# A change to a kernel

A Trainium2 kernel in raw Bass. Each change is traced through the code before it is run; then its result is given, and at the end why.

## The inputs

From the reference program:

~~~python
kernel_name = 'mk_conv_attn_hybrid_d2_conv_nchw128_r4_3943ef'
~~~

The reference program's inputs, by name, type and shape:

~~~text
x: float32 [16, 32, 16, 16]
L0_conv_weight_comp: float32 [32, 169]
L0_conv_kpe: float32 [1, 1, 51, 51]
L1_attn_Wq: float32 [32, 32]
L1_attn_bq: float32 [32]
L1_attn_Wk: float32 [32, 32]
L1_attn_bk: float32 [32]
L1_attn_Wv: float32 [32, 32]
L1_attn_bv: float32 [32]
L1_attn_Wo: float32 [32, 32]
L1_attn_bo: float32 [32]
L1_attn_Ws: float32 [32, 1]
L1_attn_bs: float32 [1]
L1_ffn_ffn_w1: float32 [33, 19, 32, 128]
L1_ffn_ffn_b1: float32 [33, 19, 128]
L1_ffn_ffn_w2: float32 [33, 19, 128, 32]
L1_ffn_ffn_b2: float32 [33, 19, 32]
L1_ffn_wq: float32 [33, 19, 32, 32]
L1_ffn_wk: float32 [33, 19, 32, 32]
L1_ffn_wv: float32 [33, 19, 32, 32]
L1_ffn_wo: float32 [33, 19, 32, 32]
L1_ffn_attn_mask: bool [33, 19]
L1_ffn_ffn_mask: bool [33, 19]
~~~

## The kernel

This version passes the check below. Parts that the changes do not touch are left out, as marked.

~~~python
import numpy as np
import concourse.bass as bass
from concourse import mybir
from contextlib import ExitStack
F32 = mybir.dt.float32
BF16 = mybir.dt.bfloat16
I32 = mybir.dt.int32
U32 = mybir.dt.uint32
U8 = mybir.dt.uint8
U16 = mybir.dt.uint16
ALU = mybir.AluOpType
ACT = mybir.ActivationFunctionType
AX = mybir.AxisListType
P = 128
B, C, HW = 16, 32, 16
S = HW * HW
NH = S // P
NG = B * C // P
GB = B // NG
KS = 51
R = KS // 2
YH = P // HW
# ... lines 23 to 26 left out
NOPS, NSTEPS, HID = 19, 33, 128
SCALE = float(np.float32(1.0 / np.sqrt(C)))
# ... lines 29 to 44 left out
def constants():
    ident = np.eye(P, dtype=np.float32)
# ... lines 47 to 53 left out
    rows = np.arange(P)
# ... lines 55 to 61 left out
    rank = np.tile(NOPS - np.arange(NOPS, dtype=np.float32), (P, 1))
# ... lines 63 to 84 left out
def build(nc, d):
    with ExitStack() as ctx:
        def sb(name, shape, dt=F32):
            return ctx.enter_context(nc.sbuf_tensor(name, shape, dt))
        def sem(name):
            return ctx.enter_context(nc.semaphore(name))
# ... lines 91 to 93 left out
        at = [0]
# ... lines 95 to 98 left out
        ident = part(constf, P)
# ... lines 100 to 104 left out
        rank = part(constf, NOPS)[0:1, :]
        at[0] = 0
        identb = part(constb, P).bitcast(BF16)
# ... lines 108 to 110 left out
        onesb = sb("onesb", [B, P], BF16)
# ... lines 112 to 131 left out
        xc = sb("xc", [P, NH, B, C])
# ... lines 133 to 139 left out
        xt = sb("xt", [P, NG, S])
        kt = sb("kt", [P, NG, S])
        yT = sb("yT", [P, NG, S])
        hT = sb("hT", [P, NG, S])
        outT = sb("outT", [P, NG, S])
        qz = sb("qz", [P, B, S])
        v = sb("v", [P, NH, B, C])
        NPB, NTB = 3, 2 * GB
        prob = [sb(f"prob{i}", [P, NH, S]) for i in range(NPB)]
        relu = big[:, 0:GB * NG * S].rearrange("p (q g s) -> p q g s", q=GB, g=NG)
        probT = [big[:, (GB * NG + NH * i) * S:(GB * NG + NH * (i + 1)) * S].rearrange("p (h s) -> p h s", h=NH)
                 for i in range(NTB)]
        nmax = sb("nmax", [P, B, NH])
        esum = sb("esum", [P, B, NH])
        einv = sb("einv", [P, B, NH])
        negm = sb("negm", [P, NH, S], BF16)
# ... lines 156 to 159 left out
        wvl, wor, bvc = wl2[:, 0:GB * C], wl2[:, GB * C:GB * C + C], wl2[:, GB * C + C:GB * C + C + 1]
        bqs = sb("bqs", [P, 1])
        bdq = sb("bdq", [P, NG * C])
        bdk = sb("bdk", [P, NG * C])
        bdv = sb("bdv", [P, NG * C])
        bda = sb("bda", [P, NG * C])
# ... lines 166 to 175 left out
        spk = sb("spk", [B, S], BF16)
# ... lines 177 to 185 left out
        row = sb("row", [1, C])
        top = sb("top", [1, 1])
        hit = sb("hit", [1, NOPS])
        opi = sb("opi", [1, 1], I32)
        wa = sb("wa", [C, 2 * GB * C + 2 * C])
        w1r = sb("w1r", [P, HID])
        wf = sb("wf", [HID, C + 2])
        w1z = sb("w1z", [P, GB, HID])
        wfs = sb("wfs", [HID, C + 2])
        w2s, b1s, b2s = wfs[:, 0:C], wfs[:, C:C + 1], wfs[:, C + 1:C + 2]
        tabd = nc.dram_tensor("step_table", [NOPS, NSTEPS + 1], I32)
        bank = [ctx.enter_context(nc.psum_tensor(f"bank{i}", [P, 512], F32)) for i in range(8)]
        s_xrev, s_xin, s_cb, s_cf, s_mask, s_w81, s_kpe, s_wl1, s_wl2, s_tabl = (sem(n) for n in (
            "reversed_x_loaded", "x_loaded", "constb_loaded", "constf_loaded", "mask_loaded", "w81_loaded", "kpe_loaded",
            "attn_weights_loaded", "attn_value_weights_loaded", "step_masks_loaded"))
        s_tabi, s_tabmove = sem("step_table_ready"), sem("step_table_moved")
        s_wA, s_wF, s_out = sem("step_attn_weights_loaded"), sem("step_ffn_weights_loaded"), sem("out_stored")
        s_dve = sem("dve_chain")
        s_zero, s_w81p = sem("pool_constants_written"), sem("w81_parts_ready")
        s_gb, s_ga = sem("table_b_in_psum"), sem("table_a_in_psum")
        s_gcopy = [sem("table_a_banks_copied"), sem("table_b_banks_copied")]
        s_mean, s_xc, s_sq, s_vh, s_vhs, s_vp, s_std, s_rstd = (sem(n) for n in (
            "mean_in_psum", "x_centred", "x_squared", "half_vars_in_psum", "half_vars_copied", "vars_in_psum",
            "deviation_ready", "rstd_ready"))
        s_conv, s_convA, s_convD = sem("conv_in_psum"), sem("conv_scaled_by_act"), sem("conv_scaled_by_dve")
        s_lnc, s_lns, s_lnv, s_lnd, s_ln = (sem(n) for n in (
            "half_centred", "half_squared", "variance_ready", "ln_deviation_ready", "half_normed"))
        s_bd, s_bdv, s_bvo, s_spk, s_negm, s_vb = (sem(n) for n in (
            "block_weights_ready", "value_weights_ready", "value_bias_ready", "spikes_ready", "mask_ready", "v_bias_added"))
        s_t2 = sem("residual_after_attention_ready")
        s_task, s_da, s_dd = sem("task_in_psum"), sem("task_drained_by_act"), sem("task_drained_by_dve")
# ... lines 217 to 236 stand in the diff
        K_CUR = K_PRE + NG
        K_Q = K_CUR + 3
        K_V = K_Q + 2 * NG
        K_CNT = K_V + NG
        K_ATT = K_CNT + 1
        K_YTOK = K_ATT + len(ATTY)
        K_H0 = K_YTOK + len(YTOK)
        STATIC = TOEP + CONVT + PRE + ATTY + YTOK + H0
        assert K_H0 + len(H0) == len(STATIC) and K_ATT == len(TOEP + CONVT + PRE)
        LATT = LPRE + ATTY
        HORDER = [("H", 0), ("H", 1), ("H", 2), ("H", 3), ("H", 4), ("H", 5), ("Z", 0), ("Z", 1), ("H", 6), ("H", 7),
                  ("Z", 2), ("Z", 3)]
        assert len(HORDER) == len(FF)
        def count(who, owners):
# ... lines 251 to 264 stand in the diff
                    wait(pe, s_dd, self.d, 0)
            def filled(self, eng, k):
                wait(eng, s_task, self.at, k + 1)
            def drained(self, eng, k):
                wait(eng, s_da, self.a, count("A", self.owners[:k]))
                wait(eng, s_dd, self.d, count("D", self.owners[:k]))
        st = Tasks(STATIC)
        def rep(ap, n):
            p, m = ap.shape
            return ap.unsqueeze(1).broadcast_to([p, n, m])
        def flat(ap):
            names = "abcd"[:len(ap.shape) - 1]
            return ap.rearrange(f"p {' '.join(names)} -> p ({' '.join(names)})")
        @block.sync
        def _(sp):
# ... lines 280 to 293 left out
            sp.dma_start(flat(maskc[:, :, :]), d["maskc"]).then_inc(s_mask, 16)
# ... lines 295 to 304 left out
            sp.wait_ge(s_op, 1)
# ... lines 306 to 308 left out
            with sp.While(lambda: sp.snap(reg_code) < NONE):
# ... lines 310 to 316 left out
                sp.dma_start(wa[:, :], d["wa"][bass.ds(n, 1), :, :].rearrange("o p n -> (o p) n")).then_inc(s_wA, 16)
# ... lines 318 to 324 left out
                sp.wait_ge(s_op, r)
# ... lines 326 to 348 left out
        def _(pool):
            nc.gpsimd.memset(ones256[:, :], 1.0 / S).then_inc(s_zero, 1)
            nc.gpsimd.memset(eps[:, :], 1e-5).then_inc(s_zero, 1)
            nc.gpsimd.memset(onesb[:, :], 1.0).then_inc(s_zero, 1)
            nc.gpsimd.memset(dsum[:, :], 0.0).then_inc(s_zero, 1)
            nc.gpsimd.memset(qz[:, :, :], 0.0).then_inc(s_zero, 1)
            nc.gpsimd.memset(w1z[:, :, :], 0.0).then_inc(s_zero, 1)
            pool.wait_ge(s_bvo, 1)
            for g in range(NG):
                wait(pool, s_da, 0, count("A", STATIC[:K_V + g + 1]))
                for h in range(NH):
                    vg = v[:, h, g * GB:(g + 1) * GB, :]
                    nc.gpsimd.tensor_tensor(vg, vg, rep(bvo[:, :], GB), ALU.add).then_inc(s_vb, 1)
# ... lines 362 to 368 left out
            pool.wait_ge(s_op, 1)
            pool.reg_load(reg_op, opi[0:1, 0:1])
            op = pool.snap(reg_op, min_val=0, max_val=NOPS - 1)
            pool.reg_load(reg_code, tab[0:1, bass.ds(op * (NSTEPS + 1) + NSTEPS, 1)])
            with pool.While(lambda: pool.snap(reg_code) < NONE):
                pool.reg_alu(reg_step, reg_code, 2, ALU.logical_shift_right)
                pool.reg_alu(reg_kind, reg_code, 3, ALU.bitwise_and)
                b = pool.snap(reg_step, min_val=0, max_val=NSTEPS - 1)
                kind = pool.snap(reg_kind)
                nc.gpsimd.memset(seen[:, :], 0.0).then_inc(s_seen, 1)
                with pool.If(kind >= 2):
                    attention_pool(pool, reg_att)
                r = pool.snap(reg_r) + 1
                pool.wait_ge(s_op, r)
                pool.reg_alu(reg_r, reg_r, 1, ALU.add)
# ... lines 384 to 398 stand in the diff
                if b >= 2:
                    wait(pe, s_PT, base, b - 1)
                for jh in range(NH):
                    for ih in range(NH):
                        mm = pe.transpose(bank[2 + b % 2][:, jh * S + ih * P:jh * S + (ih + 1) * P],
                                          prob[b % NPB][:, ih, jh * P:(jh + 1) * P], ident)
                mm.then_inc(s_T, 1)
            def weigh(g):
                t.fill_wait(pe, k0 + g)
                wait(pe, s_PT, base, GB * (g + 1))
                for jh in range(NH):
                    for q in range(GB):
                        b = g * GB + q
# ... lines 412 to 422 stand in the diff
            weigh(NG - 1)
        @block.tensor
        def _(pe):
            pe.wait_ge(s_cb, 16)
            pe.wait_ge(s_w81p, 1)
            cexp = colexp.rearrange("k (t b s) -> k t (b s)", t=2, s=8)
            def table(tb, x, out):
                return pe.matmul(out[:, (x % 5) * 3 * C:(x % 5 + 1) * 3 * C], cexp[:, tb, (HW - 1 - x) * 8:(2 * HW - 1 - x) * 8],
                                 flat(w81p[:, :, :]), start=True, stop=True)
            for x in range(HW):
                mm = table(1, x, bank[4 + x // 5])
            mm.then_inc(s_gb, 1)
            pe.wait_ge(s_zero, 3)
            pe.wait_ge(s_xrev, 16)
            for h in range(NH):
                mm = pe.matmul(bank[1][:, :], ones256[:, :], flat(xrev[:, h, :, :]), start=(h == 0), stop=(h == NH - 1))
            mm.then_inc(s_mean, 1)
            for x in range(HW):
                if x == HW - 1:
                    pe.wait_ge(s_xc, NH)
                mm = table(0, x, bank[(2, 3, 0, 1)[x // 5]])
            mm.then_inc(s_ga, 1)
            for e in range(NE):
# ... lines 446 to 449 left out
                if e == 12:
                    pe.wait_ge(s_sq, 2)
                    for cg in range(CG):
                        mm = pe.matmul(bank[2][:, cg:cg + 1], flat(sqc[:, cg * GB:(cg + 1) * GB, :, :]), ones256[:, 0:1],
                                       start=True, stop=True)
                    mm.then_inc(s_vh, 1)
# ... lines 456 to 459 left out
                st.fill_wait(pe, e)
                a0 = YH - e + HW - 1
                for i in range(3):
                    mm = pe.matmul(st.bank(e)[:, :], rowsel[:, a0 * HW:(a0 + YH) * HW],
                                   flat(gtab[:, 1 if e < YH else 0, i, :, :]), start=(i == 0), stop=(i == 2))
                mm.then_inc(s_task, 1)
            st.drained(pe, K_CONVT)
            pe.wait_ge(s_std, 1)
            for j in range(CG // 2):
                for cg in (2 * j, 2 * j + 1):
                    for hi in range(NH):
                        for q in range(GB):
                            c = cg * GB + q
                            if hi == 0:
                                left, rows = flat(xcc[:, c, :, :]), NH * B
                            else:
                                left, rows = xcc[:, c, 1, :], B
                            mm = pe.matmul(bank[j][q * 32:q * 32 + rows, (cg % 2) * S:(cg % 2 + 1) * S], left,
                                           flat(toep[:, c, (1 - hi) * YH:(3 - hi) * YH, :]), start=(hi == 0), stop=(hi == 1),
                                           tile_position=(0, q * 32))
                mm.then_inc(s_conv, 1)
            for h in range(NH):
                st.fill_wait(pe, K_CONVT + h)
                for cg in range(CG):
                    if cg % 2 == 0:
                        pe.wait_ge(s_convA if cg % 4 == 0 else s_convD, cg // 4 + 1)
                    mm = pe.matmul(st.bank(K_CONVT + h)[:, cg * GB * B:(cg + 1) * GB * B], convr[:, cg, h * P:(h + 1) * P], pick,
                                   start=True, stop=True)
                mm.then_inc(s_task, 1)
            def transposed(t, k, src, g):
                t.fill_wait(pe, k)
# ... lines 491 to 499 stand in the diff
                    mm = pe.matmul(t.bank(k)[:, h * P:(h + 1) * P], src[:, g, h * P:(h + 1) * P], w, start=True, stop=True)
                mm.then_inc(s_task, 1)
            pe.wait_ge(s_ln, NH)
            for g in range(NG):
                transposed(st, K_PRE + g, xh, g)
            pe.wait_ge(s_bd, 1)
            st.drained(pe, K_CUR)
            st.fill_wait(pe, K_CUR)
            for g in range(NG):
# ... lines 509 to 526 stand in the diff
            for h in range(NH):
                st.fill_wait(pe, K_YTOK + h)
                for g in range(NG):
                    mm = pe.transpose(st.bank(K_YTOK + h)[:, g * P:(g + 1) * P], yT[:, g, h * P:(h + 1) * P], ident)
                mm.then_inc(s_task, 1)
            pe.wait_ge(s_t2, 1)
            for g in range(NG):
                transposed(st, K_H0 + g, tok, g)
# ... lines 535 to 546 stand in the diff
            reg_code, reg_op, reg_step, reg_kind, reg_r = (
                pe.alloc_register("pe_" + n) for n in ("code", "op", "step", "kind", "round"))
            pe.reg_mov(reg_r, 1)
            pe.wait_ge(s_tabmove, 32)
            pe.wait_ge(s_op, 1)
            pe.reg_load(reg_op, opi[0:1, 0:1])
            op = pe.snap(reg_op, min_val=0, max_val=NOPS - 1)
            pe.reg_load(reg_code, tab[0:1, bass.ds(op * (NSTEPS + 1) + NSTEPS, 1)])
            with pe.While(lambda: pe.snap(reg_code) < NONE):
                pe.reg_alu(reg_step, reg_code, 2, ALU.logical_shift_right)
                pe.reg_alu(reg_kind, reg_code, 3, ALU.bitwise_and)
                b = pe.snap(reg_step, min_val=0, max_val=NSTEPS - 1)
                kind = pe.snap(reg_kind)
                r = pe.snap(reg_r)
# ... lines 561 to 594 stand in the diff
                            t.drained(pe, max(i for i in hid if HORDER[i][1] // GB == n // 2) + 1)
                            for q in range(GB):
# ... lines 597 to 603 stand in the diff
                r = pe.snap(reg_r) + 1
                pe.wait_ge(s_op, r)
                pe.reg_alu(reg_r, reg_r, 1, ALU.add)
                pe.reg_load(reg_op, opi[0:1, 0:1])
                op = pe.snap(reg_op, min_val=0, max_val=NOPS - 1)
                pe.reg_load(reg_code, tab[0:1, bass.ds(op * (NSTEPS + 1) + (NSTEPS - 1) - b, 1)])
        def attention_act(act, base, t, k0, dst):
            def drain(g):
                t.filled(act, k0 + g)
                nc.scalar.activation(dst[:, g, :], t.bank(k0 + g)[:, 0:S], ACT.Copy).then_inc(s_da, 1)
            for b in range(B):
                wait(act, s_nm, base, b + 1)
# ... lines 616 to 622 stand in the diff
                    drain((b - 6) // GB)
            drain(NG - 1)
        @block.scalar
        def _(act):
            def copy_table(t, i, src):
                n = min(5, HW - 5 * i)
                nc.scalar.activation(gtab[:, t, :, :, 5 * i:5 * i + n].rearrange("p t c x -> p x (t c)"),
                                     src[:, 0:n * 3 * C].rearrange("p (x n) -> p x n", x=n), ACT.Copy).then_inc(s_gcopy[t], 1)
            def ln_act(n):
                for h in range(NH):
                    act.wait_ge(s_lnc, NH * n + h + 1)
                    nc.scalar.activation(sq[:, h, :, :], xc[:, h, :, :], ACT.Square).then_inc(s_lns, 1)
                act.wait_ge(s_lnv, NH * (n + 1))
                nc.scalar.activation(dev[:, :], var[:, :], ACT.Sqrt, bias=eps[:, :], scale=1.0 / C).then_inc(s_lnd, 1)
# ... lines 637 to 643 left out
            for i in range(2):
                cs = slice(i * C // 2, (i + 1) * C // 2)
                nc.scalar.activation(flat(sqc[:, cs, :, :]), flat(xcc[:, cs, :, :]), ACT.Square).then_inc(s_sq, 1)
            act.wait_ge(s_vh, 1)
            nc.scalar.activation(vhalf[:, :], bank[2][:, 0:CG], ACT.Copy).then_inc(s_vhs, 1)
# ... lines 649 to 652 left out
            for j in range(0, CG // 2, 2):
                act.wait_ge(s_conv, j + 1)
                for cg in (2 * j, 2 * j + 1):
                    cp = nc.scalar.activation(convr[:, cg, :], bank[j][:, (cg % 2) * S:(cg % 2 + 1) * S], ACT.Copy,
                                              scale=rstd[:, cg:cg + 1])
                cp.then_inc(s_convA, 1)
            ln_act(0)
            def copy(t, k, dst, src):
                t.filled(act, k)
                nc.scalar.activation(dst, src, ACT.Copy).then_inc(s_da, 1)
# ... lines 663 to 666 left out
            nc.scalar.activation(cur[:, :], st.bank(K_CUR)[0:B, 0:S], ACT.Identity, bias=bsr[0:B, :]).then_inc(s_da, 1)
            act.wait_ge(s_zero, 6)
            act.wait_ge(s_bd, 1)
            for g in range(NG):
                k = K_Q + g
                st.filled(act, k)
                for q in range(GB):
                    rows = slice(q * C, (q + 1) * C)
                    cp = nc.scalar.activation(qz[rows, g * GB + q, :], st.bank(k)[rows, 0:S], ACT.Identity,
                                              bias=bqs[rows, :], scale=SCALE)
                cp.then_inc(s_da, 1)
            for g in range(NG):
                k = K_Q + NG + g
                st.filled(act, k)
                nc.scalar.activation(kt[:, g, :], st.bank(k)[:, 0:S], ACT.Identity, bias=bkr).then_inc(s_da, 1)
            def copy_values(t, k, g):
                t.filled(act, k)
                nc.scalar.activation(v[:, :, g * GB:(g + 1) * GB, :].rearrange("p h b c -> p h (b c)"),
                                     t.bank(k)[:, 0:S].rearrange("p (h n) -> p h n", h=NH), ACT.Copy).then_inc(s_da, 1)
# ... lines 686 to 699 left out
            reg_code, reg_op, reg_step, reg_kind, reg_r = (
                act.alloc_register("act_" + n) for n in ("code", "op", "step", "kind", "round"))
            act.reg_mov(reg_r, 1)
            act.wait_ge(s_tabmove, 32)
            act.wait_ge(s_op, 1)
            act.reg_load(reg_op, opi[0:1, 0:1])
            op = act.snap(reg_op, min_val=0, max_val=NOPS - 1)
            act.reg_load(reg_code, tab[0:1, bass.ds(op * (NSTEPS + 1) + NSTEPS, 1)])
            with act.While(lambda: act.snap(reg_code) < NONE):
                act.reg_alu(reg_step, reg_code, 2, ALU.logical_shift_right)
                act.reg_alu(reg_kind, reg_code, 3, ALU.bitwise_and)
                b = act.snap(reg_step, min_val=0, max_val=NSTEPS - 1)
                kind = act.snap(reg_kind)
                r = act.snap(reg_r)
                with act.If(kind >= 2):
# ... lines 715 to 727 stand in the diff
                with act.If(kind != 2):
                    t = Tasks(FF, act.snap(reg_task))
                    act.wait_ge(s_w1z, r)
                    for k, (what, n) in enumerate(HORDER):
                        if FF[k] == "A":
                            t.filled(act, k)
                            if what == "H":
                                gp, q = divmod(n, GB)
                                nc.scalar.activation(relu[:, q, 2 * gp:2 * gp + 2, :],
                                                     t.bank(k)[:, :].rearrange("p (g s) -> p g s", g=2),
                                                     ACT.Relu, bias=b1s).then_inc(s_da, 1)
                            else:
                                nc.scalar.activation(hT[:, n, :], t.bank(k)[:, 0:S], ACT.Identity, bias=b2s).then_inc(s_da, 1)
                    act.reg_alu(reg_task, reg_task, len(FF), ALU.add)
                r = act.snap(reg_r) + 1
                act.wait_ge(s_op, r)
# ... lines 744 to 748 left out
        def _(dve):
            chain = {"base": 0, "n": 0}
            def link(ins):
                chain["n"] += 1
                ins.then_inc(s_dve, 1)
                dve.wait_ge(s_dve, chain["base"] + chain["n"])
# ... lines 755 to 776 left out
            for e in range(NE):
                st.filled(dve, e)
                nc.vector.tensor_tensor(toep[:, :, e, :], st.bank(e)[:, :].rearrange("p (c x) -> p c x", x=HW),
                                        rep(toepk[:, e, :], C), ALU.add).then_inc(s_dd, 1)
# ... lines 781 to 790 left out
            nc.vector.tensor_scalar(flat(wsb[:, :, :]), colsel, wsr, None, ALU.mult).then_inc(s_bd, 1)
            dve.wait_ge(s_tabl, 16)
            nc.vector.memset(tabf[:, 0:1], float(NONE))
            link(nc.vector.tensor_copy(maskf[:, :, :], masks8[:, :, :]))
            nc.vector.tensor_tensor(anyf[:, :], maskf[:, 0, :], maskf[:, 1, :], ALU.max)
            link(nc.vector.scalar_tensor_tensor(code[:, :], maskf[:, 0, :], 2.0, maskf[:, 1, :], ALU.mult, ALU.add))
            link(nc.vector.tensor_tensor(code[:, :], code[:, :], stepcode, ALU.add))
            link(nc.vector.tensor_tensor(code[:, :], code[:, :], anyf[:, :], ALU.mult))
            link(nc.vector.tensor_scalar(codem[:, :], code[:, :], float(NONE), None, ALU.add))
            link(nc.vector.tensor_tensor_scan(tabf[:, 1:NSTEPS + 1], codem[:, :], codem[:, :], float(NONE), ALU.min, ALU.min))
            nc.vector.tensor_copy(tabi[:, :], tabf[:, :]).then_inc(s_tabi, 1)
            for j in range(1, CG // 2, 2):
                dve.wait_ge(s_conv, j + 1)
                for cg in (2 * j, 2 * j + 1):
# ... lines 805 to 810 stand in the diff
                    residual(h)
                    link(nc.vector.tensor_reduce(mu[:, hb], tok[:, h, :, :], AX.X, ALU.add))
# ... lines 813 to 818 stand in the diff
                dve.wait_ge(s_lnd, n + 1)
                link(nc.vector.reciprocal(inv[:, :], dev[:, :]))
                for h in range(NH):
                    nc.vector.tensor_tensor(xh[:, h, :, :], xc[:, h, :, :],
                                            inv[:, h * B:(h + 1) * B].unsqueeze(2).broadcast_to([P, B, C]), ALU.mult).then_inc(s_ln, 1)
            dve.wait_ge(s_xin, 16)
            def conv_residual(h):
                st.filled(dve, K_CONVT + h)
                nc.vector.tensor_tensor(tok[:, h, :, :], xin[:, h, :, :],
                                        st.bank(K_CONVT + h)[:, :].rearrange("p (c b) -> p b c", b=B), ALU.add).then_inc(s_dd, 1)
                wait(dve, s_dd, 0, count("D", STATIC[:K_CONVT + h + 1]))
            layernorm(0, conv_residual)
            def drain_half(t, k, dst):
                for g in range(1, NG, 2):
                    t.filled(dve, k + g)
                    nc.vector.tensor_copy(dst[:, g, :], t.bank(k + g)[:, 0:S]).then_inc(s_dd, 1)
            def block_diagonal(dst, src, scale):
                return nc.vector.scalar_tensor_tensor(dst[:, :], src, scale, blk, ALU.mult, ALU.mult)
            drain_half(st, K_PRE, xt)
# ... lines 838 to 840 left out
            nc.vector.tensor_tensor(bdv[:, :], st.bank(K_CUR + 1)[:, 0:P], blk, ALU.mult).then_inc(s_bdv, 1)
            dve.wait_ge(s_bdv, 1)
            nc.vector.memset(spm[:, 0:1], 0.0).then_inc(s_dd, 1)
            st.filled(dve, K_CUR + 2)
            nc.vector.tensor_copy(bvo[:, :], st.bank(K_CUR + 2)[:, 0:C]).then_inc(s_bvo, 1)
            dve.wait_ge(s_bvo, 1)
            nc.vector.memset(spm[:, 0:1], 0.0).then_inc(s_dd, 1)
            wait(dve, s_da, 0, count("A", STATIC[:K_CUR + 1]))
# ... lines 849 to 862 left out
            with dve.If(dve.snap(reg_u) != 0):
                with dve.Fori(0, LIF_BLOCKS) as _i:
                    with dve.If(dve.snap(reg_u) != 0):
                        chain["base"], chain["n"] = dve.snap(reg_c), 0
                        sweeps()
                        dve.reg_alu(reg_c, reg_c, chain["n"], ALU.add)
                        dve.reg_load(reg_u, unsettled[0:1, 0:1])
            chain["base"], chain["n"] = dve.snap(reg_c), 0
            nc.vector.tensor_scalar(spk[:, :], mem[:, :], 1.0, None, ALU.is_ge).then_inc(s_spk, 1)
            nc.vector.tensor_tensor(tokb[:, :, :, :].rearrange("p h b c -> p (h b) c"),
                                    tok[:, :, :, :].rearrange("p h b c -> p (h b) c"), rep(bor, NH * B), ALU.add)
            st.filled(dve, K_CNT)
            link(nc.vector.tensor_scalar(spm[:, :], st.bank(K_CNT)[:, 0:S], 0.5, NEG, ALU.is_lt, ALU.mult))
            dve.wait_ge(s_mask, 16)
            nc.vector.tensor_tensor(negm[:, :, :], maskc[:, :, :], rep(spm[:, :], NH), ALU.add).then_inc(s_negm, 1)
            nc.vector.memset(mu[:, 0:1], 0.0).then_inc(s_dd, 1)
# ... lines 879 to 885 stand in the diff
                        m = nc.vector.tensor_scalar(nmax[:, b, :], nmax[:, b, :], -FLOOR, None, ALU.min)
                    m.then_inc(s_nm, 1)
                def invert(b):
                    wait(dve, s_P, base, b + 1)
                    if masked:
                        link(nc.vector.tensor_scalar(esum[:, b, :], esum[:, b, :], 1e-30, None, ALU.max))
                    nc.vector.reciprocal(einv[:, b, :], esum[:, b, :]).then_inc(s_ri, 1)
# ... lines 893 to 906 stand in the diff
                st.filled(dve, K_YTOK + h)
                nc.vector.tensor_tensor(flat(tok[:, h, :, :]), flat(tokb[:, h, :, :]), st.bank(K_YTOK + h)[:, :],
                                        ALU.add).then_inc(s_dd, 1)
                wait(dve, s_dd, 0, count("D", STATIC[:K_YTOK + h + 1]))
                if h == NH - 1:
# ... lines 912 to 930 stand in the diff
            reg_code, reg_op, reg_step, reg_kind, reg_r = (
                dve.alloc_register("dve_" + n) for n in ("code", "op", "step", "kind", "round"))
            dve.reg_mov(reg_r, 1)
            dve.wait_ge(s_tabmove, 32)
            dve.wait_ge(s_op, 1)
            dve.reg_load(reg_op, opi[0:1, 0:1])
            op = dve.snap(reg_op, min_val=0, max_val=NOPS - 1)
            dve.reg_load(reg_code, tab[0:1, bass.ds(op * (NSTEPS + 1) + NSTEPS, 1)])
            with dve.While(lambda: dve.snap(reg_code) < NONE):
                dve.reg_alu(reg_step, reg_code, 2, ALU.logical_shift_right)
                dve.reg_alu(reg_kind, reg_code, 3, ALU.bitwise_and)
                b = dve.snap(reg_step, min_val=0, max_val=NSTEPS - 1)
                kind = dve.snap(reg_kind)
                r = dve.snap(reg_r)
                with dve.If(kind >= 2):
# ... lines 946 to 972 stand in the diff
                    nc.vector.tensor_copy(w1z[rows, q, :], w1r[rows, :])
# ... lines 974 to 989 stand in the diff
                                gp, q = divmod(n, GB)
                                nc.vector.tensor_scalar(relu[:, q, 2 * gp:2 * gp + 2, :],
                                                        t.bank(k)[:, :].rearrange("p (g s) -> p g s", g=2), b1s, 0.0,
# ... lines 993 to 1002 stand in the diff
                dve.reg_alu(reg_r, reg_r, 1, ALU.add)
# ... lines 1004 to 1010 stand in the diff
def kernel(**inputs):
    import numpy as _np
    import concourse.bacc as _bacc
    from concourse import mybir as _mybir
    from concourse.bass_utils import run_bass_kernel_spmd as _run
    g = {k: _np.asarray(a) for k, a in inputs.items()}
    steps = NSTEPS * NOPS
# ... lines 1018 to 1026 left out
    at = {n: g["L1_attn_" + n] for n in ("Wq", "Wk", "Wv", "Wo", "Ws", "bq", "bk", "bv", "bo", "bs")}
    ff = {n: g["L1_ffn_" + n].reshape((steps,) + g["L1_ffn_" + n].shape[2:])
          for n in ("wq", "wk", "wv", "wo", "ffn_w1", "ffn_b1", "ffn_w2", "ffn_b2")}
    arrays = {
# ... lines 1031 to 1036 left out
        "wa": _np.concatenate([_np.tile(swapped(ff["wq"]), (1, 1, GB)), _np.tile(swapped(ff["wv"]), (1, 1, GB)),
# ... lines 1038 to 1052 left out
~~~

## The check

Each version is built for the chip and then run in the instruction-level simulator with its race detector on. The run must end, and the outputs must be finite and agree with the reference within bounds. A version can fail by a data race, a semaphore race, a deadlock, NaN or inf, wrong values, a read of memory that it has not written, or a refusal by the build. The simulator fills memory that was never written with NaN and refuses most reads of bytes that still belong to an earlier tile.

## Change 1, to the kernel above

~~~diff
--- before.py
+++ after.py
@@ -217,20 +217,24 @@
         s_S, s_nm, s_P, s_ri, s_Pn, s_T, s_PT = (sem(n) for n in (
             "scores_in_psum", "row_max_ready", "exponentials_ready", "row_sums_inverted", "probs_ready",
             "probsT_in_psum", "probsT_copied"))
-        s_w1z, s_row, s_op, s_seen = sem("ffn_weights_placed"), sem("token0_in_psum"), sem("op_ready"), sem("op_seen_by_pool")
+        s_w1z, s_row, s_op, s_seen, s_wp, s_bd2 = sem("ffn_weights_placed"), sem("token0_in_psum"), sem("op_ready"), sem("op_seen_by_pool"), sem(
+            "step_weight_products_in_psum"), sem("step_block_weights_ready")
         s_fin = sem("out_ready")
         block = ctx.enter_context(nc.Block())
         def wait(eng, s, base, k):
             if type(base) is int and base + k <= 0:
                 return
             eng.wait_ge(s, base + k)
+        RING = 3
+        SCORES = (0, 1, 4)
+        AHEAD = len(SCORES)
         TOEP = "D" * NE
         CONVT = "DD"
         PRE = "ADAD" + "A" + "D" + "D" + "AAAA" + "AAAA" + "AAAA" + "D"
         ATTY = "AAAA"
         YTOK = "DD"
         H0 = "AAAA" + "ADAD"
-        LPRE = "DD" + "ADAD" + "ADAD"
+        LPRE = "ADAD" + "ADAD"
         FF = "ADADAD" + "AD" + "AD" + "AD"
         K_CONVT = len(TOEP)
         K_PRE = K_CONVT + len(CONVT)
@@ -251,14 +255,14 @@
             return sum(o == who for o in owners)
         W_FFN = 16 * (GB + 1)
         class Tasks:
-            def __init__(self, owners, at=0, a=0, d=0, first=0):
-                self.owners, self.at, self.a, self.d, self.first = owners, at, a, d, first
+            def __init__(self, owners, at=0, a=0, d=0):
+                self.owners, self.at, self.a, self.d = owners, at, a, d
             def bank(self, k):
-                return bank[4 + (self.first + k) % 4]
+                return bank[8 - RING + k % RING]
             def fill_wait(self, pe, k):
-                if k >= 4:
-                    who = self.owners[k - 4]
-                    n = count(who, self.owners[:k - 3])
+                if k >= RING:
+                    who = self.owners[k - RING]
+                    n = count(who, self.owners[:k - RING + 1])
                     wait(pe, s_da if who == "A" else s_dd, self.a if who == "A" else self.d, n)
                 elif k == 0:
                     wait(pe, s_da, self.a, 0)
@@ -384,15 +388,22 @@
                 pool.reg_load(reg_op, opi[0:1, 0:1])
                 op = pool.snap(reg_op, min_val=0, max_val=NOPS - 1)
                 pool.reg_load(reg_code, tab[0:1, bass.ds(op * (NSTEPS + 1) + (NSTEPS - 1) - b, 1)])
+        def product_pe(pe, t, k, lhsT, rhs, cols):
+            t.fill_wait(pe, k)
+            pe.matmul(t.bank(k)[:, 0:cols], lhsT, rhs, start=True, stop=True).then_inc(s_task, 1)
         def attention_pe(pe, base, t, k0, keys, masked):
             def scores(b):
-                if b >= 2:
-                    wait(pe, s_P, base, b - 1)
+                if b >= AHEAD:
+                    wait(pe, s_P, base, b - AHEAD + 1)
                 for ih in range(NH):
-                    out = bank[b % 2][:, ih * S:(ih + 1) * S]
-                    mm = pe.matmul(out, qz[:, b, ih * P:(ih + 1) * P], keys[:, b // GB, :], start=True, stop=not masked)
-                    if masked:
-                        mm = pe.matmul(out, identb, negm[:, ih, :], start=False, stop=True)
+                    mm = pe.matmul(bank[SCORES[b % AHEAD]][:, ih * S:(ih + 1) * S], qz[:, b, ih * P:(ih + 1) * P],
+                                   keys[:, b // GB, :], start=(ih == 0 or not masked), stop=not masked)
+                if not masked:
+                    mm.then_inc(s_S, 1)
+            def add_mask(b):
+                for ih in range(NH):
+                    mm = pe.matmul(bank[SCORES[b % AHEAD]][:, ih * S:(ih + 1) * S], identb, negm[:, ih, :],
+                                   start=False, stop=(ih == NH - 1))
                 mm.then_inc(s_S, 1)
             def turn(b):
                 wait(pe, s_Pn, base, b + 1)
@@ -412,11 +423,19 @@
                         mm = pe.matmul(t.bank(k0 + g)[q * C:(q + 1) * C, 0:S], v[:, jh, b, :], probT[b % NTB][:, jh, :],
                                        start=(jh == 0), stop=(jh == NH - 1), tile_position=(0, q * C))
                 mm.then_inc(s_task, 1)
-            scores(0)
-            scores(1)
+            for b in range(AHEAD):
+                scores(b)
+            if masked:
+                pe.wait_ge(s_spk, 1)
+                product_pe(pe, st, K_CNT, onesb[:, :], spk[:, :], S)
+                pe.wait_ge(s_negm, 1)
+                for b in range(AHEAD):
+                    add_mask(b)
             for b in range(B):
-                if b + 2 < B:
-                    scores(b + 2)
+                if b + AHEAD < B:
+                    scores(b + AHEAD)
+                    if masked:
+                        add_mask(b + AHEAD)
                 turn(b)
                 if b % GB == 0 and b:
                     weigh(b // GB - 1)
@@ -491,9 +510,6 @@
                 for h in range(NH):
                     mm = pe.transpose(t.bank(k)[:, h * P:(h + 1) * P], flat(src[:, h, g * GB:(g + 1) * GB, :]), ident)
                 mm.then_inc(s_task, 1)
-            def product(t, k, lhsT, rhs, cols):
-                t.fill_wait(pe, k)
-                pe.matmul(t.bank(k)[:, 0:cols], lhsT, rhs, start=True, stop=True).then_inc(s_task, 1)
             def values(t, k, src, g, w):
                 t.fill_wait(pe, k)
                 for h in range(NH):
@@ -509,18 +525,16 @@
                 mm = pe.matmul(st.bank(K_CUR)[0:B, 0:S], wsb[:, g, :], xt[:, g, :], start=(g == 0), stop=(g == NG - 1))
             mm.then_inc(s_task, 1)
             pe.wait_ge(s_wl2, 16)
-            product(st, K_CUR + 1, wvl, rep(wor, NG), P)
-            product(st, K_CUR + 2, bvc.broadcast_to([C, P]), wor, C)
-            for g in range(NG):
-                product(st, K_Q + g, bdq[:, :], xt[:, g, :], S)
-            for g in range(NG):
-                product(st, K_Q + NG + g, bdk[:, :], xt[:, g, :], S)
+            product_pe(pe, st, K_CUR + 1, wvl, rep(wor, NG), P)
+            product_pe(pe, st, K_CUR + 2, bvc.broadcast_to([C, P]), wor, C)
+            for g in range(NG):
+                product_pe(pe, st, K_Q + g, bdq[:, :], xt[:, g, :], S)
+            for g in range(NG):
+                product_pe(pe, st, K_Q + NG + g, bdk[:, :], xt[:, g, :], S)
             pe.wait_ge(s_bdv, 1)
             for g in range(NG):
                 values(st, K_V + g, xt, g, bdv[:, :])
-            pe.wait_ge(s_spk, 1)
-            product(st, K_CNT, onesb[:, :], spk[:, :], S)
-            pe.wait_ge(s_negm, 1)
+            st.drained(pe, K_V)
             pe.wait_ge(s_vb, NG * NH)
             attention_pe(pe, 0, st, K_ATT, kt, True)
             wait(pe, s_da, 0, count("A", STATIC[:K_YTOK]))
@@ -535,12 +549,10 @@
             pe.wait_ge(s_ln, 2 * NH)
             for g in range(NG):
                 transposed(st, K_H0 + NG + g, xh, g)
-            st.drained(pe, len(STATIC))
-            def token0():
-                pe.matmul(bank[0][0:1, 0:C], hT[:, 0, 0:1], ident[:, 0:C], start=True, stop=True).then_inc(s_row, 1)
-            token0()
             reg_att, reg_task, reg_da, reg_dd = (pe.alloc_register(n) for n in ("pe_att", "pe_task", "pe_da", "pe_dd"))
             pe.reg_mov(reg_att, B)
+            reg_wp = pe.alloc_register("pe_weight_products")
+            pe.reg_mov(reg_wp, 0)
             pe.reg_mov(reg_task, len(STATIC))
             pe.reg_mov(reg_da, count("A", STATIC))
             pe.reg_mov(reg_dd, count("D", STATIC))
@@ -561,34 +573,39 @@
                 with pe.If(kind >= 2):
                     att = pe.snap(reg_att)
                     t = Tasks(LATT, pe.snap(reg_task), pe.snap(reg_da), pe.snap(reg_dd))
+                    wp = pe.snap(reg_wp)
                     pe.wait_ge(s_wA, r * 16)
                     for i in range(2):
-                        product(t, i, wa[:, i * GB * C:(i + 1) * GB * C],
-                                rep(wa[:, (2 * GB + i) * C:(2 * GB + i + 1) * C], NG), P)
-                    wait(pe, s_dd, t.d, 2)
+                        pe.matmul(bank[2 + i][:, 0:P], wa[:, i * GB * C:(i + 1) * GB * C],
+                                  rep(wa[:, (2 * GB + i) * C:(2 * GB + i + 1) * C], NG), start=True, stop=True).then_inc(s_wp, 1)
+                    wait(pe, s_bd2, wp, 2)
                     for g in range(NG):
-                        product(t, 2 + g, bda[:, :], hT[:, g, :], S)
+                        product_pe(pe, t, g, bda[:, :], hT[:, g, :], S)
                     for g in range(NG):
-                        values(t, 2 + NG + g, hT, g, bdv[:, :])
+                        values(t, NG + g, hT, g, bdv[:, :])
                     t.drained(pe, len(LPRE))
                     attention_pe(pe, att, t, len(LPRE), hT, False)
-                    t.drained(pe, len(LATT))
+                    pe.reg_alu(reg_wp, reg_wp, 2, ALU.add)
                     pe.reg_alu(reg_att, reg_att, B, ALU.add)
                     pe.reg_alu(reg_task, reg_task, len(LATT), ALU.add)
                     pe.reg_alu(reg_da, reg_da, count("A", LATT), ALU.add)
                     pe.reg_alu(reg_dd, reg_dd, count("D", LATT), ALU.add)
                 with pe.If(kind == 2):
-                    token0()
+                    da, dd = pe.snap(reg_da), pe.snap(reg_dd)
+                    pe.wait_ge(s_da, da)
+                    pe.wait_ge(s_dd, dd)
+                    pe.matmul(bank[0][0:1, 0:C], hT[:, 0, 0:1], ident[:, 0:C], start=True, stop=True).then_inc(s_row, 1)
                 with pe.If(kind != 2):
                     t = Tasks(FF, pe.snap(reg_task), pe.snap(reg_da), pe.snap(reg_dd))
                     pe.wait_ge(s_w1z, r)
                     for k, (what, n) in enumerate(HORDER):
                         if what == "H":
                             gp, q = divmod(n, GB)
-                            product(t, k, w1z[:, q, :], flat(hT[:, 2 * gp:2 * gp + 2, :]), 2 * S)
-                            if n == 6:
-                                wait(pe, s_da, t.a, count("A", FF[:7]))
-                                token0()
+                            product_pe(pe, t, k, w1z[:, q, :], flat(hT[:, 2 * gp:2 * gp + 2, :]), 2 * S)
+                            if k == 1:
+                                wait(pe, s_da, t.a, 1)
+                                pe.matmul(bank[0][0:1, 0:C], relu[:, 0, 0, 0:1], w2s, start=True, stop=False)
+                                pe.matmul(bank[0][0:1, 0:C], b2s, ident[:, 0:C], start=False, stop=True).then_inc(s_row, 1)
                         else:
                             hid = [i for i, (w, m) in enumerate(HORDER) if w == "H" and m // GB <= n // 2]
                             t.fill_wait(pe, k)
@@ -597,7 +614,6 @@
                                 mm = pe.matmul(t.bank(k)[q * C:(q + 1) * C, 0:S], w2s, relu[:, q, n, :],
                                                start=True, stop=True, tile_position=(0, q * C))
                             mm.then_inc(s_task, 1)
-                    t.drained(pe, len(FF))
                     pe.reg_alu(reg_task, reg_task, len(FF), ALU.add)
                     pe.reg_alu(reg_da, reg_da, count("A", FF), ALU.add)
                     pe.reg_alu(reg_dd, reg_dd, count("D", FF), ALU.add)
@@ -616,7 +632,7 @@
                 if b >= NPB:
                     wait(act, s_T, base, b - NPB + 1)
                 for ih in range(NH):
-                    e = nc.scalar.activation(prob[b % NPB][:, ih, :], bank[b % 2][:, ih * S:(ih + 1) * S], ACT.Exp,
+                    e = nc.scalar.activation(prob[b % NPB][:, ih, :], bank[SCORES[b % AHEAD]][:, ih * S:(ih + 1) * S], ACT.Exp,
                                              bias=nmax[:, b, ih:ih + 1], accum_out=esum[:, b, ih:ih + 1])
                 e.then_inc(s_P, 1)
                 if b >= 6 and (b - 6) % GB == 0:
@@ -715,13 +731,13 @@
                     att = act.snap(reg_att)
                     t = Tasks(LATT, act.snap(reg_task))
                     for g in range(0, NG, 2):
-                        t.filled(act, 2 + g)
+                        t.filled(act, g)
                         for q in range(GB):
                             rows = slice(q * C, (q + 1) * C)
-                            cp = nc.scalar.activation(qz[rows, g * GB + q, :], t.bank(2 + g)[rows, 0:S], ACT.Copy)
+                            cp = nc.scalar.activation(qz[rows, g * GB + q, :], t.bank(g)[rows, 0:S], ACT.Copy)
                         cp.then_inc(s_da, 1)
                     for g in range(0, NG, 2):
-                        copy_values(t, 2 + NG + g, g)
+                        copy_values(t, NG + g, g)
                     attention_act(act, att, t, len(LPRE), hT)
                     act.reg_alu(reg_att, reg_att, B, ALU.add)
                     act.reg_alu(reg_task, reg_task, len(LATT), ALU.add)
@@ -805,6 +821,16 @@
                     cp = nc.vector.tensor_scalar(convr[:, cg, :], bank[j][:, (cg % 2) * S:(cg % 2 + 1) * S],
                                                  rstd[:, cg:cg + 1], None, ALU.mult)
                 cp.then_inc(s_convD, 1)
+            def argmax_op(values):
+                link(nc.vector.tensor_reduce(top[:, :], values, AX.X, ALU.max))
+                link(nc.vector.scalar_tensor_tensor(hit[:, :], values, top[:, :], rank, ALU.is_ge, ALU.mult))
+                link(nc.vector.tensor_reduce(top[:, :], hit[:, :], AX.X, ALU.max))
+                nc.vector.tensor_scalar(opi[:, :], top[:, :], -1.0, float(NOPS), ALU.mult, ALU.add).then_inc(s_op, 1)
+            def pick_op(r):
+                dve.wait_ge(s_row, r)
+                dve.wait_ge(s_seen, r)
+                link(nc.vector.tensor_copy(row[:, :], bank[0][0:1, 0:C]))
+                argmax_op(row[:, 0:NOPS])
             def layernorm(n, residual):
                 for h in range(NH):
                     hb = slice(h * B, (h + 1) * B)
@@ -813,6 +839,9 @@
                     link(nc.vector.tensor_scalar(mu[:, hb], mu[:, hb], -1.0 / C, None, ALU.mult))
                     nc.vector.tensor_tensor(xc[:, h, :, :], tok[:, h, :, :], mu[:, hb].unsqueeze(2).broadcast_to([P, B, C]),
                                             ALU.add).then_inc(s_lnc, 1)
+                if n == 1:
+                    dve.wait_ge(s_lnc, NH * (n + 1))
+                    argmax_op(xc[0:1, 0, 0, 0:NOPS])
                 for h in range(NH):
                     dve.wait_ge(s_lns, NH * n + h + 1)
                     nc.vector.tensor_reduce(var[:, h * B:(h + 1) * B], sq[:, h, :, :], AX.X, ALU.add).then_inc(s_lnv, 1)
@@ -879,7 +908,7 @@
             def attention_dve(base, masked):
                 def row_max(b):
                     wait(dve, s_S, base, b + 1)
-                    m = nc.vector.tensor_reduce(nmax[:, b, :], bank[b % 2][:, :].rearrange("p (h j) -> p h j", h=NH), AX.X,
+                    m = nc.vector.tensor_reduce(nmax[:, b, :], bank[SCORES[b % AHEAD]][:, :].rearrange("p (h j) -> p h j", h=NH), AX.X,
                                                 ALU.max, negate=True)
                     if masked:
                         link(m)
@@ -893,14 +922,14 @@
                 def copy_probT(b):
                     wait(dve, s_T, base, b + 1)
                     nc.vector.tensor_copy(flat(probT[b % NTB]), bank[2 + b % 2][:, :]).then_inc(s_PT, 1)
-                row_max(0)
-                row_max(1)
+                for b in range(AHEAD):
+                    row_max(b)
                 invert(0)
                 for b in range(B):
-                    if b + 2 < B:
-                        row_max(b + 2)
                     if b + 1 < B:
                         invert(b + 1)
+                    if b + AHEAD < B:
+                        row_max(b + AHEAD)
                     copy_probT(b)
             attention_dve(0, True)
             def attention_residual(h):
@@ -912,19 +941,12 @@
                     dve.sem_inc(s_t2, 1)
             layernorm(1, attention_residual)
             drain_half(st, K_H0 + NG, hT)
-            def pick_op(r):
-                dve.wait_ge(s_row, r)
-                if type(r) is not int:
-                    dve.wait_ge(s_seen, r - 1)
-                link(nc.vector.tensor_copy(row[:, :], bank[0][0:1, 0:C]))
-                link(nc.vector.tensor_reduce(top[:, :], row[:, 0:NOPS], AX.X, ALU.max))
-                link(nc.vector.scalar_tensor_tensor(hit[:, :], row[:, 0:NOPS], top[:, :], rank, ALU.is_ge, ALU.mult))
-                link(nc.vector.tensor_reduce(top[:, :], hit[:, :], AX.X, ALU.max))
-                nc.vector.tensor_scalar(opi[:, :], top[:, :], -1.0, float(NOPS), ALU.mult, ALU.add).then_inc(s_op, 1)
-            pick_op(1)
             reg_att, reg_task, reg_da, reg_dd = (dve.alloc_register(n) for n in ("dve_att", "dve_task", "dve_da", "dve_dd"))
             dve.reg_alu(reg_c, reg_c, chain["n"], ALU.add)
             dve.reg_mov(reg_att, B)
+            reg_wp, reg_ff = dve.alloc_register("dve_weight_products"), dve.alloc_register("dve_ffn_drained")
+            dve.reg_mov(reg_wp, 0)
+            dve.reg_mov(reg_ff, count("A", STATIC))
             dve.reg_mov(reg_task, len(STATIC))
             dve.reg_mov(reg_da, count("A", STATIC))
             dve.reg_mov(reg_dd, count("D", STATIC))
@@ -946,27 +968,30 @@
                     att = dve.snap(reg_att)
                     chain["base"], chain["n"] = dve.snap(reg_c), 0
                     t = Tasks(LATT, dve.snap(reg_task))
-                    t.filled(dve, 0)
-                    block_diagonal(bda, t.bank(0)[:, 0:P], SCALE).then_inc(s_dd, 1)
-                    t.filled(dve, 1)
-                    block_diagonal(bdv, t.bank(1)[:, 0:P], 1.0).then_inc(s_dd, 1)
+                    wp = dve.snap(reg_wp)
+                    for i, (diagonal, scale) in enumerate(((bda, SCALE), (bdv, 1.0))):
+                        dve.wait_ge(s_wp, wp + (i + 1))
+                        block_diagonal(diagonal, bank[2 + i][:, 0:P], scale).then_inc(s_bd2, 1)
                     for g in range(1, NG, 2):
-                        t.filled(dve, 2 + g)
+                        t.filled(dve, g)
                         for q in range(GB):
                             rows = slice(q * C, (q + 1) * C)
-                            cp = nc.vector.tensor_copy(qz[rows, g * GB + q, :], t.bank(2 + g)[rows, 0:S])
+                            cp = nc.vector.tensor_copy(qz[rows, g * GB + q, :], t.bank(g)[rows, 0:S])
                         cp.then_inc(s_dd, 1)
                     for g in range(1, NG, 2):
-                        k = 2 + NG + g
+                        k = NG + g
                         t.filled(dve, k)
                         nc.vector.tensor_copy(v[:, :, g * GB:(g + 1) * GB, :].rearrange("p h b c -> p h (b c)"),
                                               t.bank(k)[:, 0:S].rearrange("p (h n) -> p h n", h=NH)).then_inc(s_dd, 1)
                     attention_dve(att, False)
                     dve.reg_alu(reg_c, reg_c, chain["n"], ALU.add)
+                    dve.reg_alu(reg_wp, reg_wp, 2, ALU.add)
                     dve.reg_alu(reg_att, reg_att, B, ALU.add)
                     dve.reg_alu(reg_task, reg_task, len(LATT), ALU.add)
                     dve.reg_alu(reg_da, reg_da, count("A", LATT), ALU.add)
                     dve.reg_alu(reg_dd, reg_dd, count("D", LATT), ALU.add)
+                ff = dve.snap(reg_ff)
+                dve.wait_ge(s_da, ff)
                 dve.wait_ge(s_wF, r * W_FFN)
                 for q in range(GB):
                     rows = slice(q * C, (q + 1) * C)
@@ -974,16 +999,16 @@
                 nc.vector.tensor_copy(wfs[:, :], wf[:, :]).then_inc(s_w1z, 1)
                 chain["base"], chain["n"] = dve.snap(reg_c), 0
                 with dve.If(kind == 2):
-                    pick_op(r + 1)
+                    pick_op(r)
                 with dve.If(kind != 2):
                     t = Tasks(FF, dve.snap(reg_task), dve.snap(reg_da), dve.snap(reg_dd))
                     dve.wait_ge(s_w1z, r)
                     picked = False
                     for k, (what, n) in enumerate(HORDER):
                         if FF[k] == "D":
-                            if k > 8 and not picked:
+                            if k > 1 and not picked:
                                 chain["n"] = 0
-                                pick_op(r + 1)
+                                pick_op(r)
                                 picked = True
                             t.filled(dve, k)
                             if what == "H":
@@ -993,10 +1018,10 @@
                                                         ALU.add, ALU.max).then_inc(s_dd, 1)
                             else:
                                 nc.vector.tensor_scalar(hT[:, n, :], t.bank(k)[:, 0:S], b2s, None, ALU.add).then_inc(s_dd, 1)
-                    t.drained(dve, len(FF))
                     dve.reg_alu(reg_task, reg_task, len(FF), ALU.add)
                     dve.reg_alu(reg_da, reg_da, count("A", FF), ALU.add)
                     dve.reg_alu(reg_dd, reg_dd, count("D", FF), ALU.add)
+                    dve.reg_alu(reg_ff, reg_da, 0, ALU.add)
                 dve.reg_alu(reg_c, reg_c, chain["n"], ALU.add)
                 r = dve.snap(reg_r) + 1
                 dve.wait_ge(s_op, r)
@@ -1004,7 +1029,9 @@
                 dve.reg_load(reg_op, opi[0:1, 0:1])
                 op = dve.snap(reg_op, min_val=0, max_val=NOPS - 1)
                 dve.reg_load(reg_code, tab[0:1, bass.ds(op * (NSTEPS + 1) + (NSTEPS - 1) - b, 1)])
-            dve.wait_ge(s_da, dve.snap(reg_da))
+            da, dd = dve.snap(reg_da), dve.snap(reg_dd)
+            dve.wait_ge(s_da, da)
+            dve.wait_ge(s_dd, dd)
             for i in range(2):
                 gs = slice(2 * i, 2 * i + 2)
                 nc.vector.tensor_tensor(outT[:, gs, :], outT[:, gs, :], hT[:, gs, :], ALU.add).then_inc(s_fin, 1)
~~~

### Trace

1. Hunks in order.
 - Semaphores `s_wp` and `s_bd2`, and `RING = 3`, `SCORES = (0, 1, 4)`, `AHEAD = 3`; `LPRE` loses "DD".
 - `Tasks.bank` moves to banks 5, 6, 7, and `fill_wait` looks three tasks back.
 - `product_pe` is hoisted. Scores run three ahead, and the mask is added by a separate `add_mask`.
 - `K_CNT` moves inside the masked attention, and `st.drained(pe, K_V)` is added.
 - Static `token0` is removed. Step weight products go to banks 2 and 3. The row matmul goes to bank 0 at k == 1, from `relu` and `w2s`. End-of-round `drained` calls go.
 - ACT indices shift by two.
 - DVE: `argmax_op` inside `layernorm(1)`, `pick_op(r)`, a new row_max/invert order, `reg_ff`, and final waits on both drain semaphores.

2. Ring arithmetic. Task k fills bank 5 + k%3. For k=3 the owner is `owners[0]`, counted over `owners[:1]`; for k=11 in FF the owner is `owners[8]` over `owners[:9]`. The count is inclusive of the task being evicted. A new `Tasks` restarts at bank 5 whatever the previous length. Its k=0 branch waits `self.a` and `self.d`, all previous drains, so k=1 and 2 are also free. For static k=0 to 2, banks 5 to 7 held table B. Task 0 reads `gtab[:, 1, i, :, :]` over every x, which needs all four bank copies. The copy waits themselves are in omitted lines.

3. Could bank 4 or the conv banks still be read when the first scores arrive? Bank 4 was table B only, and its copy feeds `gtab`. Banks 0 and 1 held conv results; before transposing them PE waits `s_convA` and `s_convD` up to 2 each. `st.drained(pe, K_V)` covers `qz` and `kt`, whose drains are the eight "A" tasks at K_Q to K_V-1. Closed.

4. Masked accumulation. `start=(ih == 0 or not masked)`: ih=0 starts and clears the bits of the whole bank. ih=1 does not start, finds clear bits in columns 256 to 511 and overwrites. `add_mask` then finds set bits in both halves and adds. The Trainium skill's PSUM page gives exactly this: the first matmul clears the 2 KiB bank in the written quadrants, later groups overwrite where clear, and bits are per bank, so work in banks 1, 4 and the ring does not disturb bank 0. For b=3, `s_P >= 1` means exp(0) has read bank 0, and exp(0) follows row_max(0). `s_S` increments once per head, in `add_mask` when masked.

5. Does moving `K_CNT` create a cycle? PE waits `s_spk`, fills K_CNT after K_V+1 is drained by ACT, and waits `s_negm`. DVE produces both before `attention_dve`. Pool's value additions depend on `s_bvo` and ACT drains only. No wait leads back to the heads.

6. Attention pipeline. DVE does row_max(0..2), invert(0), then at b: invert(b+1), row_max(b+3), copy_probT(b). At b=0, invert(1) needs exp(1), whose maximum exists. At b=3, invert(4) needs exp(4), which needs turn(1); row_max(6) needs scores(6), issued at PE b=3 after exp(3). ACT stops after exp(6) for drain(0). weigh(0) is at PE b=4 and needs copies 0 to 3. turn(4) needs exp(4) and invert(4), both earlier. So it runs. At PE b=12, scores(15) needs exp(12), and weigh(2) precedes ACT's drain(2) after exp(14). The tail has no new score waits. Closed.

7. `drain(0)` writes hT[:,0,:] while dynamic scores use hT as keys. With three ahead, scores 0 to 7 are issued before weigh(0); the group-0 reads are heads 0 to 3, complete before weigh(0) signals. Running further ahead moves reads earlier, the safe direction.

8. Weight products in banks 2 and 3. The previous attention's `weigh(NG-1)` made PE wait for `s_PT` at base+16, so the DVE reads of both banks are over. DVE waits wp+1 and wp+2, and writes `bda` and `bdv`. PE then waits `s_bd2 >= wp + 2` before using them, and before `turn(0)` reuses bank 2. Both engines add 2 to their own `reg_wp` inside `kind >= 2`. Old readers of `bda` precede the new products on PE; MATMULs complete in program order by the skill's TensorE page. Product k=0 waits for the hT drains.

9. Indices in LATT: owners are ADADADAD AAAA. ACT takes g=0,2 and 4,6, DVE takes 1,3 and 5,7, and attention starts at 8. They agree on both sides.

10. First operation. Old row: hT[0:32,0,0], the normalized token of batch 0. New: `xc[0:1, 0, 0, 0:NOPS]`, the same channels before multiplying by one positive `inv`. The ordering is the same. DVE waits `s_lnc` at 4 before reading, and each intermediate is linked. `reg_c` later adds the full `chain["n"]`.

11. Later operations. At k=1 PE waits `s_da` at t.a+1, so relu of task H0 exists. `relu[:,0,0,0:1]` with `w2s` gives batch 0, token 0. Adding `b2s` times `ident[:,0:C]` gives b2 for the first 32 rows, matching Z0's row block q=0. Bank 0 was last read for head 15, before turn(15), or by the preceding row copy, before its `s_op`. DVE drains k=1, then picks before k=3. PE needs only ACT's task 0 for this row, so no cycle.

12. May `opi` be overwritten before its readers finish? Setup leaves `s_op` at 1; round r uses `s_row >= r` and `s_seen >= r` and raises it to r+1. PE has read before `s_row`. ACT is proved by one FF drain, or by the attention drains when kind is 2. Pool is proved by `s_seen`. SP is proved by DVE's `wait_ge(s_wF, r * W_FFN)`, as far as the printed lines show. Each engine raises its own r.

13. Removed round-end drains: `w1z` and `wfs` are rewritten next round. DVE waits `s_da` at `ff`, all ACT drains of the last FF. It has itself waited for task 11, so PE's Z3 is complete, and the row matmul was waited on in `pick_op`. DVE's own last read of `b2s` precedes the write to `wfs` on its FIFO queue; it is a write after a read, with four `w1z` copies between. The skill's VectorE warning concerns read-after-write, and it says a next op normally waits for the pipe to drain. A kind-2 round leaves `reg_ff` old, and adds no reader. In round 1 `ff` is the static ACT count, behind ACT's `s_zero` wait at 6, so Pool's zero memset of `w1z` is ordered.

14. SP may reload `wa`, `w1r` and `wf` once `s_op` reaches r+1. DVE saw `s_wp` for the products, and its weight copies precede the argmax. SP's own waits are partly omitted. The final add waits both `da` and `dd`, covering odd hT groups and a zero-round exit.

15. PSUM operands: the new row matmul is one bank, fp32, 128-partition operands in SBUF. The block-diagonal reads take one tensor from PSUM. Both are legal.

16. No fault was found. The riskiest new access is the early rewrite of `wfs`/`w1z` after the FF drain was removed, closed against PE's and ACT's reads by `dve.wait_ge(s_da, ff)` together with DVE's wait on task 11. Next is the split mask accumulation, closed by `start=(ih == 0 or not masked)`. The remaining risk lies in omitted SP lines and in same-engine write-after-read. The forecast is a pass.

Verdict before the run: it passes the check (chance of passing: 85 in 100).

### Result

The version passed the check.

## Why change 1 passed

A near version failed with a data race:

~~~text
RaceCondition: Single-core race (core 0)
READ(hT) without proper synchronization with prior op WRITE(hT) which is DVE instruction #375, but this READ is only synchronized with DVE instructions through #374.
Prior Instruction I-2700 : DVE TensorScalarPtr wait:S[task_in_psum]>=R[DVE_tmp_2697] out=[dt.float32@hT_set+768:[[1024, 128], [1, 256]]] in=[dt.float32@bank7_set:[[512, 128], [1, 256]], dt.float32@wfs_set+33:[[34, 128], [1, 1]]] op0=AluOpType.add reverse0=False op1=AluOpType.bypass reverse1=False apply_transpose=False is_tensor_scalar_addr=False is_scalar_tensor_tensor=False is_tensor_tensor_scan=False negate_second_output=False  update:S[task_drained_by_dve]++1
[cut]
~~~

From that version to this one:

~~~diff
--- before.py
+++ after.py
@@ -1030,5 +1030,7 @@
                 op = dve.snap(reg_op, min_val=0, max_val=NOPS - 1)
                 dve.reg_load(reg_code, tab[0:1, bass.ds(op * (NSTEPS + 1) + (NSTEPS - 1) - b, 1)])
-            dve.wait_ge(s_da, dve.snap(reg_da))
+            da, dd = dve.snap(reg_da), dve.snap(reg_dd)
+            dve.wait_ge(s_da, da)
+            dve.wait_ge(s_dd, dd)
             for i in range(2):
                 gs = slice(2 * i, 2 * i + 2)
~~~

The easiest place to break is the final `outT` + `hT` addition. Change 1 removes `t.drained(dve, len(FF))`. With `k = len(FF)`, that call made DVE wait on both `s_da` and `s_dd` at the end of each feed-forward round, so it ordered DVE's own `hT` writes before the final read. The new lines `da, dd = dve.snap(reg_da), dve.snap(reg_dd)` and `dve.wait_ge(s_dd, dd)` restore that order after the loop.

The near version waits only on `s_da`. Its message names a write of `hT_set+768` from `bank7_set`: 768/256 = 3, and task 11 uses bank 5 + 11 % 3 = 7, so this is `("Z", 3)`, owned by DVE, the last drain. The read was ordered only through #374, and the write is #375. The reader is cut; it is likely the i = 1 addition, over groups 2 and 3.

The rule comes from the message and from the VectorE page of the Trainium skill: program order and the DRAIN do not make a same-engine read-after-write safe, and a semaphore does. At a zero-round exit the same wait, at `count("D", STATIC)`, covers the odd groups written by `drain_half(st, K_H0 + NG, hT)`; no separate run of that path is shown.

On a chip. No chip run of this version is shown, and a pass in the simulator leaves that open.

The trace in hindsight. The forecast was right. Step 14 decided it: "The final add waits both `da` and `dd`, covering odd hT groups and a zero-round exit". It did not tie this to the removed `t.drained(dve, len(FF))`, and step 16 ranked the `wfs`/`w1z` rewrite as riskiest instead. The recounts hold: ring banks 5 to 7, scores 0 to 7 before `weigh(0)`, and `s_PT` at base + 16. Steps 2, 12 and 14 rest partly on left-out copy or SP waits. The pass settles, for the checker only, those waits in the rounds that ran, and leaves open the same-engine write-after-read doubt of step 13.

To carry over. When an end-of-round drain wait is removed from a DVE loop, list every later DVE read of what DVE itself wrote, including the read after the loop exits, and check that each still has a wait that covers the write, or an explicit drain.
